# A change to a kernel

A Trainium2 kernel in raw Bass. Each change is traced through the code before it is run; then its result is given, and at the end why.

## The inputs

The reference program's inputs, by name, type and shape:

~~~text
L0_attn_x: float32 [8, 512, 256]
L0_attn_Wq: float32 [256, 256]
L0_attn_bq: float32 [256]
L0_attn_Wk: float32 [256, 256]
L0_attn_bk: float32 [256]
L0_attn_Wv: float32 [256, 256]
L0_attn_bv: float32 [256]
L0_ffn_gate_w: float32 [8, 256]
L0_ffn_gate_b: float32 [8]
L0_ffn_rms_w: float32 [8]
L0_ffn_w1: float32 [8, 256, 512]
L0_ffn_b1: float32 [8, 512]
L0_ffn_w2: float32 [8, 512, 256]
L0_ffn_b2: float32 [8, 256]
L1_attn_Wq: float32 [256, 16, 64]
L1_attn_Wkv_down: float32 [256, 64]
L1_attn_Wk_up: float32 [64, 16, 64]
L1_attn_Wv_up: float32 [64, 16, 64]
L1_attn_Wout: float32 [16, 64, 256]
L1_ffn_attention_mask: float32 [4, 1, 1024, 1024]
L1_ffn_position_ids: int32 [4, 1024]
L1_ffn_router_w: float32 [256, 1]
L1_ffn_router_b: float32 [1]
L1_ffn_wq: float32 [256, 256]
L1_ffn_wk: float32 [256, 256]
L1_ffn_wv: float32 [256, 256]
L1_ffn_wo: float32 [256, 256]
L1_ffn_w1: float32 [256, 1024]
L1_ffn_w2: float32 [1024, 256]
L1_ffn_ln1: float32 [256]
L1_ffn_ln2: float32 [256]
~~~

## The kernel

This version passes the check below. Parts that the changes do not touch are left out, as marked.

~~~python
from contextlib import ExitStack
import numpy as np
import concourse.bass as bass
from concourse import mybir
F32 = mybir.dt.float32
F16 = mybir.dt.float16
I32 = mybir.dt.int32
U32 = mybir.dt.uint32
ALU = mybir.AluOpType
ACT = mybir.ActivationFunctionType
AX = mybir.AxisListType
P = 128
BATCH, SEQ, D = 8, 512, 256
TILES = SEQ // P
KD = D // P
EXPERTS, EXPERT_HID = 8, 512
HID_TILES = EXPERTS * EXPERT_HID // P
HEADS, HEAD_DIM = 16, 16
# ... lines 19 to 22 left out
RSQRT_STEPS = 11
# ... lines 24 to 44 left out
def rsqrt_newton(dve, step, at, v, y, t):
    rsqrt_start(dve, step, at, v, y)
    for n in range(3):
        rsqrt_step(dve, step, at + 2 + 3 * n, v, y, t)
# ... lines 49 to 72 left out
def pool_variance(pool, step, at, stats, col, const, var, minus_half):
# ... lines 74 to 78 left out
    pool.tensor_tensor(squares, stats[:, :, 2], stats[:, :, 5], ALU.add).then_inc(step, 1)
# ... lines 80 to 85 left out
    pool.tensor_tensor(squares, squares, eps, ALU.add).then_inc(step, 1)
    pool.wait_ge(step, at + 8)
    pool.tensor_tensor(var, gap, squares, ALU.add).then_inc(step, 1)
    pool.wait_ge(step, at + 9)
    pool.tensor_tensor(minus_half, var, minus, ALU.mult).then_inc(step, 1)
def pool_newton(pool, step, at, const, minus_half, y, t):
    for n in range(3):
# ... lines 93 to 97 left out
        pool.tensor_tensor(t, t, const[:, 5, :], ALU.add).then_inc(step, 1)
# ... lines 99 to 110 left out
LATENT = 64
MLA_HEADS, MLA_DIM = 16, 64
# ... lines 113 to 125 left out
class LatentSources:
    def __init__(self, nc, stack, program, io):
        def sb(name, shape, dt=F32):
            return stack.enter_context(nc.sbuf_tensor(f"latent_{name}", shape, dt, side="right"))
        def sem(name):
            return program.enter_context(nc.semaphore(f"latent_{name}"))
# ... lines 132 to 137 left out
        self.down = sb("down", [P, KD, LATENT])
        self.k_in, self.v_in, self.q_in = sem("k_in"), sem("v_in"), sem("q_in")
        self.out_in, self.down_in = sem("out_in"), sem("down_in")
    def load(self, sp):
# ... lines 142 to 146 left out
        sp.dma_start(self.down[:, :, :], io["Wkv_down"].rearrange("(k p) c -> p k c", p=P)).then_inc(self.down_in, 16)
class RouterEarly:
# ... lines 149 to 151 left out
    def __init__(self, nc, stack):
        def sb(name, shape):
            return stack.enter_context(nc.sbuf_tensor(f"router_{name}", shape, F32))
# ... lines 155 to 174 left out
    def weigh(self, dve, step, at, x, col, scratch, slots):
        if at + col >= slots:
            dve.wait_ge(step, at + col - slots + 1)
# ... lines 178 to 181 left out
def expert_and_head_layers(nc, keep, x, ident, early, sources, io):
    with ExitStack() as ctx:
        def sb(name, shape, dt=F32):
            return ctx.enter_context(nc.sbuf_tensor(name, shape, dt))
        def sem(name):
            return keep.enter_context(nc.semaphore(name))
# ... lines 188 to 209 left out
        for e in range(EXPERTS):
# ... lines 211 to 213 left out
            rows = slice(e * EXPERT_HID // P, (e + 1) * EXPERT_HID // P)
            chunks.append((io["w2"][e].rearrange("(j p) d -> p j d", p=P), (EXPERT_HID // P, D),
                           w2_hi[:, rows, :], w2_lo[:, rows, :]))
        for w, lo, hi in ((io["Wq"], 0, D), (io["Wk"], D, 2 * D), (io["Wv"], 2 * D, QKV)):
# ... lines 218 to 230 left out
        def split_chunk_head(act, c):
# ... lines 232 to 237 left out
            act.activation(chunks[c][2], staged(c), ACT.Copy, scale=WS).then_inc(chunk_head, 1)
# ... lines 239 to 302 left out
        up_done = sem("up_done")
        gelu_done = sem("gelu_done")
        tail_done = sem("g_tail_done")
        down_done = sem("down_done")
# ... lines 307 to 331 left out
        HALF = TILES // 2
# ... lines 333 to 370 left out
        def pe_stage(pe, n, freed):
            odd, first, last_stage = n % 2, n == 0, n == STAGES - 1
            def up(ht):
                if ht == 0:
                    pe.wait_ge(y_split, 4 * (n + 1))
                if first and ht % (EXPERT_HID // P) == 0:
                    pe.wait_ge(chunk_tail, 2 * (ht // (EXPERT_HID // P) + 1))
                if not (first and ht < 4):
                    pe.wait_ge(gelu_done, 2 * (n * HID_TILES + ht - 3))
                cols = slice(ht * P, (ht + 1) * P)
                for k in range(KD):
                    last = split_matmul(pe, hid[:, ht % 4, :], w1_hi[:, k, cols], w1_lo[:, k, cols],
                                        y_hi[:, odd, k, :], y_lo[:, odd, k, :], k == 0, k == KD - 1)
                last.then_inc(up_done, 1)
            def down(ht):
                if ht == 0 and not first:
                    pe.wait_ge(acc_out, 2 * n)
                pe.wait_ge(tail_done, n * HID_TILES + ht + 1)
                for k in range(KD):
                    cols = slice(k * P, (k + 1) * P)
                    last = split_matmul(pe, acc[:, k, :], w2_hi[:, ht, cols], w2_lo[:, ht, cols],
                                        g_hi[:, ht % GBUF, :], g_lo[:, ht % GBUF, :],
                                        ht == 0, ht == HID_TILES - 1)
                last.then_inc(down_done, 1)
            for ht in range(AHEAD):
                up(ht)
            for ht in range(HID_TILES):
# ... lines 398 to 418 left out
                for b in range(BATCH):
                    if slot == z_slot[b] + 4:
                        pe.wait_ge(normed, TILES * (norm_of(0, b) + 1))
                        pe.wait_ge(*freed)
                        transpose_tiles(pe, y, turn, ident[:, :]).then_inc(z_turned, 1)
# ... lines 424 to 435 left out
                if ht == NEXT_AT and not last_stage:
                    pe.wait_ge(normed, TILES * (norm_of(1, n) + 1))
                    pe.wait_ge(*freed)
                    transpose_tiles(pe, y, turn, ident[:, :]).then_inc(y_turned, 1)
# ... lines 440 to 452 left out
        def copy_acc(act, n):
            act.wait_ge(down_done, n * HID_TILES)
# ... lines 455 to 457 left out
        def add_stage(dve, n, batch):
            dve.wait_ge(acc_turned, n)
            dve.wait_ge(gate_step, n * GATE_STEPS)
            for t in range(TILES):
                xt = x[:, batch, t, :]
                dve.scalar_tensor_tensor(xt, turn_rows[:, t, :], half_gain[:, t:t + 1], xt,
                                         ALU.mult, ALU.add).then_inc(x_added, 1)
# ... lines 465 to 468 left out
        def gate_norm(dve, n, part):
# ... lines 470 to 480 left out
            dve.tensor_reduce(ms, logit_sq[:, :, :], AX.X, ALU.add).then_inc(gate_step, 1)
            dve.wait_ge(gate_step, at + 4)
            dve.tensor_scalar(ms, ms, 1.0 / EXPERTS, F32_EPS, ALU.mult, ALU.add).then_inc(gate_step, 1)
# ... lines 484 to 496 left out
        def gate_gain(dve, n):
# ... lines 498 to 500 left out
            dve.tensor_reduce(s, logit[:, :, :], AX.X, ALU.add).then_inc(gate_step, 1)
            dve.wait_ge(gate_step, at + 1)
            dve.tensor_scalar(s, s, 1e-6, 1.0, ALU.mult, ALU.add).then_inc(gate_step, 1)
# ... lines 504 to 507 left out
        def split_turned(dve, hi, lo, turned, count, split, at):
            dve.wait_ge(turned, count)
            for k in range(KD):
                dve.tensor_copy(hi[:, k, :], turn[:, k, :]).then_inc(split, 1)
            dve.wait_ge(split, at + KD)
            for k in range(KD):
                dve.tensor_tensor(lo[:, k, :], turn[:, k, :], hi[:, k, :], ALU.subtract).then_inc(split, 1)
        def rows_qkv(dve, j, t):
            at = HEAD_STEPS * j + tile_at(t)
            dve.wait_ge(qkv_done, TILES * j + t + 1)
            dve.scalar_tensor_tensor(qk[:, :], turn[:, 0, :], 1.0 / WS, qkv_bias[:, 0:2 * D],
                                     ALU.mult, ALU.add).then_inc(head_step, 1)
            dve.scalar_tensor_tensor(v_rows[:, t, :].rearrange("p (d j) -> p d j", d=HEAD_DIM),
                                     turn[:, 1, 0:D].rearrange("p (d j) -> p d j", d=HEAD_DIM), 1.0 / WS,
                                     qkv_bias[:, 2 * D:QKV].rearrange("p (j d) -> p d j", d=HEAD_DIM),
                                     ALU.mult, ALU.add).then_inc(head_step, 1)
# ... lines 524 to 534 left out
            dve.tensor_tensor(out[:, :, :, 1], r[2], r[3], ALU.add).then_inc(head_step, 1)
        def rows_score(dve, j, t, g):
# ... lines 537 to 546 left out
            dve.tensor_reduce(score[:, row:row + GROUP, :], pr, AX.X, ALU.add).then_inc(head_step, 1)
        def half_rows(i):
            return slice(i * HALF * HEADS, (i + 1) * HALF * HEADS)
        def score_shift(dve, j, i):
            at = HEAD_STEPS * j + tile_at(HALF * (i + 1) - 1) + 16
            rows = half_rows(i)
            dve.wait_ge(head_step, at)
            dve.tensor_reduce(s_col[:, 0, rows], score[:, rows, :], AX.X, ALU.max).then_inc(head_step, 1)
# ... lines 555 to 558 left out
        def score_sum(dve, j, i):
            at = HEAD_STEPS * j + value_at(HALF * i) - 2
            rows = half_rows(i)
            dve.wait_ge(head_exp, 2 * j + i + 1)
            dve.tensor_reduce(s_col[:, 1, rows], score[:, rows, :], AX.X, ALU.add).then_inc(head_step, 1)
            dve.wait_ge(head_step, at + 1)
            dve.reciprocal(s_col[:, 2, rows], s_col[:, 1, rows]).then_inc(head_step, 1)
        def rows_values(dve, j, t, g):
# ... lines 567 to 575 left out
            dve.tensor_reduce(o_rows[:, t, g * GROUP * HEAD_DIM:(g + 1) * GROUP * HEAD_DIM].rearrange(
                "p (i d) -> p i d", d=HEAD_DIM), pr, AX.X, ALU.add).then_inc(head_step, 1)
        def add_attention(dve, j):
# ... lines 579 to 584 left out
            dve.tensor_tensor(x[:, j, :, :], x[:, j, :, :], o_rows[:, :, :], ALU.add).then_inc(head_step, 1)
# ... lines 586 to 599 left out
        def pool_stage(pool, n):
            first = n == 0
            for ht in range(HID_TILES):
                g = ht % GBUF
                pool.wait_ge(gelu_done, 2 * (n * HID_TILES + ht + 1))
                if not (first and ht < GBUF):
                    pool.wait_ge(down_done, n * HID_TILES + ht - GBUF + 1)
# ... lines 607 to 679 left out
        def act_stage(act, n):
# ... lines 681 to 683 left out
            for ht in range(HID_TILES):
                slot = n * HID_TILES + ht
                g = ht % GBUF
                act.wait_ge(up_done, n * HID_TILES + ht + 1)
                if not (first and ht < GBUF):
                    act.wait_ge(down_done, n * HID_TILES + ht - GBUF + 1)
# ... lines 690 to 700 left out
                for b in range(BATCH):
                    if due == z_slot[b] + 3:
                        apply_norm(act, norm_of(0, b), b)
                    if due == z_slot[b] + 5:
                        act.wait_ge(z_turned, b + 1)
                        for k in range(KD):
                            act.activation(z_hi[:, k, :], turn[:, k, :], ACT.Copy).then_inc(z_split, 1)
                    for i in range(2):
                        if due == piece_slot[b][SHIFT_PIECE[i]] + 3:
                            act.wait_ge(head_step, HEAD_STEPS * b + tile_at(HALF * (i + 1) - 1) + 18)
# ... lines 711 to 714 left out
                if ht == NEXT_AT + LAG + 1 and not last_stage:
                    act.wait_ge(y_turned, n + 2)
                    for k in range(KD):
                        act.activation(y_hi[:, 1 - odd, k, :], turn[:, k, :], ACT.Copy).then_inc(y_split, 1)
# ... lines 719 to 751 left out
        with nc.Block() as block:
            @block.tensor
            def _(pe):
                small_turns(pe)
                pe.wait_ge(normed, TILES)
                transpose_tiles(pe, y, turn, ident[:, :]).then_inc(y_turned, 1)
# ... lines 758 to 805 left out
ROWS = 64
TAKEN = ROWS - 1
PAIRS = BATCH // 2
ALL_TILES = BATCH * TILES
FFN = 1024
ROUTED_EXT = D + 4
SENTINEL = -3.0e38
MASK_FLOOR = -1.0e38
RMS_EPS = 1e-6
TWO_PI_PARTS = (6.28125, 0.0019350051879882812, 3.019916050561733e-07)
ROUND = 1.5 * 2.0 ** 23
class LatentWeights:
    def __init__(self, nc, stack):
        def sb(name, shape, dt=F32):
            return stack.enter_context(nc.sbuf_tensor(f"mla_{name}", shape, dt))
# ... lines 821 to 831 left out
class LatentFold:
    FIRST_BANK = 3
    def __init__(self, nc, stack, sem, ps, ident, sources, weights):
        def sb(name, shape, dt=F32):
            return stack.enter_context(nc.sbuf_tensor(f"fold_{name}", shape, dt))
        self.ps, self.ident, self.to = ps, ident, weights
        self.wq, self.wk, self.wv, self.wout = sources.wq, sources.wk, sources.wv, sources.wout
        self.down = sources.down
# ... lines 840 to 856 left out
        ps, first = self.ps, self.FIRST_BANK
# ... lines 858 to 877 left out
    def fold(self, pe, m):
# ... lines 879 to 883 left out
        for i in range(2):
            bank = self.bank(m, i)
            rows = slice(i * MLA_DIM, (i + 1) * MLA_DIM)
# ... lines 887 to 892 left out
    def turned_copies(self, act):
        for i, w in enumerate((self.wk_t, self.wv_t)):
            act.wait_ge(self.turned, i + 1)
            act.activation(w[:, :, :].rearrange("p m c -> p (m c)"), self.ps[:, self.FIRST_BANK + i, :],
                           ACT.Copy).then_inc(self.turn_out, 1)
        for n in range(4):
            act.wait_ge(self.turned, n + 3)
            act.activation(self.wq_t[:, 2 * n:2 * n + 2, :].rearrange("p m d -> p (m d)"),
                           self.ps[:, self.FIRST_BANK + (2, 3, 4, 0)[n], :], ACT.Copy).then_inc(self.turn_out, 1)
    def folded_copies(self, act, m):
# ... lines 903 to 905 left out
        for i in range(2):
            rows = slice(i * LATENT, (i + 1) * LATENT)
# ... lines 908 to 910 left out
    def constants(self, pool):
# ... lines 912 to 931 left out
        pool.tensor_scalar(self.down[:, :, :], self.down[:, :, :], WS, None, ALU.mult).then_inc(self.down_step, 1)
        pool.wait_ge(self.down_step, 1)
        for i in range(2):
            pool.tensor_copy(to.down_hi[:, :, i, :], self.down[:, :, :]).then_inc(self.down_step, 1)
# ... lines 936 to 948 left out
def routed_layer(nc, keep, tag, x, ident, early, io, out=None, sources=None, latent=None):
    with ExitStack() as ctx:
        def sb(name, shape, dt=F32):
            return ctx.enter_context(nc.sbuf_tensor(f"{tag}_{name}", shape, dt))
        def sem(name):
            return keep.enter_context(nc.semaphore(f"{tag}_{name}"))
        ps = ctx.enter_context(nc.psum_tensor(f"{tag}_ps", [P, 8, 512], F32))
        y = sb("y", [P, BATCH, TILES, ROUTED_EXT])
        one_hot = sb("one_hot", [P, PAIRS, TILES, 2, ROWS])
        slot_hot = sb("slot_hot", [P, PAIRS, TILES, P], F16)
        stay = sb("stay", [P, TILES, BATCH])
        xs = sb("xs", [P, PAIRS, ROUTED_EXT])
# ... lines 961 to 963 left out
        w1 = sb("w1", [P, KD, FFN])
        w2 = sb("w2", [P, FFN // P, D])
        ln1 = sb("ln1", [P, D])
        ln2 = sb("ln2", [P, D])
# ... lines 968 to 970 left out
        with ExitStack() as part:
            def tmp(name, shape, dt=F32):
                return part.enter_context(nc.sbuf_tensor(f"{tag}_{name}", shape, dt))
            def tsem(name):
                return keep.enter_context(nc.semaphore(f"{tag}_{name}"))
# ... lines 976 to 991 left out
            fold = LatentFold(nc, part, tsem, ps, ident, sources, latent) if latent is not None else None
# ... lines 993 to 999 left out
            with nc.Block() as block:
                @block.sync
                def _(sp):
# ... lines 1003 to 1005 left out
                    sp.dma_start(w1[:, :, :], io["w1"].rearrange("(k p) n -> p k n", p=P)).then_inc(weights_in, 16)
                    sp.dma_start(w2[:, :, :], io["w2"].rearrange("(f p) n -> p f n", p=P)).then_inc(weights_in, 16)
                    sp.dma_start(ln1[:, :], io["ln1"].partition_broadcast(P)).then_inc(weights_in, 16)
                    sp.dma_start(ln2[:, :], io["ln2"].partition_broadcast(P)).then_inc(weights_in, 16)
# ... lines 1010 to 1026 left out
                def _(dve):
# ... lines 1028 to 1036 left out
                    dve.tensor_scalar(flat_w, flat_w, early.bias[:, 0:1], None, ALU.add).then_inc(weigh_step, 1)
# ... lines 1038 to 1072 left out
                    dve.tensor_tensor_scan(cum, ones_row, taken, 0.0, ALU.mult, ALU.add).then_inc(pick_step, 1)
# ... lines 1074 to 1076 left out
                    dve.tensor_scalar(slot, slot, -1.0, None, ALU.add).then_inc(pick_step, 1)
# ... lines 1078 to 1082 left out
                def _(pe):
                    pe.transpose(ps[:, 1, 0:16], early.pos_rows_f[:, :], ident[0:16, 0:16]).then_inc(cols_turned, 1)
# ... lines 1085 to 1087 left out
                    for t in range(TILES):
                        last = pe.transpose(ps[0:BATCH, 0, t * P:(t + 1) * P], w_col[:, :, t], ident[:, :])
                    last.then_inc(rows_turned, 1)
                    if fold is not None:
                        for m in range(FOLDS_EARLY):
                            fold.fold(pe, m)
                    pe.wait_ge(pick_step, 2 + 2 * (ROWS // 8) + 9)
                    for i, r in ((0, 5), (1, 3)):
                        for t in range(TILES):
                            at = 64 * i + t * BATCH
                            last = pe.transpose(ps[:, 2, at:at + BATCH], row[:, r, t * P:(t + 1) * P],
                                                ident[0:BATCH, 0:BATCH])
                    last.then_inc(cols_turned, 1)
                    if fold is not None:
# ... lines 1102 to 1104 left out
                def _(act):
                    if fold is not None:
                        fold.turned_copies(act)
                    for b in range(BATCH):
                        if b == early.BATCHES:
                            act.wait_ge(norm_step, COLUMNS_AT)
                        if fold is not None and b >= BATCH - FOLDS_EARLY:
                            fold.folded_copies(act, b - BATCH + FOLDS_EARLY)
                        for t in range(TILES):
                            col = TILES * b + t
                            act.activation(y[:, b, t, 0:D], x[:, b, t, :], ACT.Identity, bias=shift[:, col:col + 1],
                                           scale=rstd[:, col:col + 1])
                    if fold is not None:
# ... lines 1118 to 1124 left out
        h_t = sb("h_t", [P, KD, PAIRS * P])
        col = sb("col", [P, 4, PAIRS])
# ... lines 1127 to 1133 left out
        s = sb("s", [P, 2, HEADS, ROWS])
# ... lines 1135 to 1138 left out
        x1 = sb("x1", [P, PAIRS, D])
        gel = qk_t[:, :, :, :].rearrange("p r a n -> p (r a n)").rearrange("p (f n) -> p f n", f=FFN // P)
        proc = s[:, 0, :, :].rearrange("p h c -> p (h c)").rearrange("p (r d) -> p r d", r=PAIRS)
        proc_hi = sb("proc_hi", [P, PAIRS, D], F16)
        proc_lo = sb("proc_lo", [P, PAIRS, D], F16)
# ... lines 1144 to 1153 left out
        rms_step = sem("rms_step")
        h_turned = sem("h_turned")
        h_out = sem("h_out")
# ... lines 1157 to 1166 left out
        s_step = sem("s_step")
# ... lines 1168 to 1174 left out
        ot_out = sem("ot_out")
        wo_done = sem("wo_done")
        x1_out = sem("x1_out")
        up_done = sem("up_done")
        gel_out = sem("gel_out")
        down_done = sem("down_done")
        proc_step = sem("proc_step")
        put_done = sem("put_done")
# ... lines 1183 to 1201 stand in the diff
            n = PAIRS * HEAD_DIM // 2
            a, k, r = ang[:, 0, :], ang[:, 1, :], ang[:, 2:4, :]
            dve.tensor_tensor(a.rearrange("p (r i) -> p r i", r=PAIRS),
                              xs[:, :, D + 1:D + 2].to_broadcast([P, PAIRS, HEAD_DIM // 2]),
                              inv_freq[:, :].unsqueeze(1).to_broadcast([P, PAIRS, HEAD_DIM // 2]),
                              ALU.mult).then_inc(ang_step, 1)
            at = 1
            for i, quarter in enumerate((0.0, 0.25)):
                dve.wait_ge(ang_step, at)
                dve.tensor_scalar(k, a, float(1.0 / (2.0 * np.pi)), quarter, ALU.mult, ALU.add).then_inc(ang_step, 1)
                dve.wait_ge(ang_step, at + 1)
                dve.tensor_scalar(k, k, ROUND, None, ALU.add).then_inc(ang_step, 1)
                dve.wait_ge(ang_step, at + 2)
                dve.tensor_scalar(k, k, ROUND, None, ALU.subtract).then_inc(ang_step, 1)
                src = a
                for m, part in enumerate(TWO_PI_PARTS):
                    dve.wait_ge(ang_step, at + 3 + m)
                    dve.scalar_tensor_tensor(r[:, i, :], k, -part, src, ALU.mult, ALU.add).then_inc(ang_step, 1)
                    src = r[:, i, :]
                dve.wait_ge(ang_step, at + 6)
                dve.tensor_scalar(r[:, i, :], r[:, i, :], float(np.pi / 2) * i, float(np.float32(np.pi)) * (1 - 1e-7),
                                  ALU.add, ALU.min).then_inc(ang_step, 1)
                dve.wait_ge(ang_step, at + 7)
                dve.tensor_scalar(r[:, i, :], r[:, i, :], -float(np.float32(np.pi)) * (1 - 1e-7), None,
                                  ALU.max).then_inc(ang_step, 1)
                at += 8
        ANG_STEPS = 1 + 16
        QK_BANK = (3, 4, 5, 6)
# ... lines 1230 to 1236 stand in the diff
                    last = pe.matmul(ps[i * ROWS:(i + 1) * ROWS, 3 + pr, 0:ROUTED_EXT],
                                     one_hot[:, pr, t, i, :], y[:, 2 * pr + i, t, :],
                                     start=(t == 0), stop=(t == TILES - 1))
            last.then_inc(gathered, 1)
        def turn_hot(pe, pr):
            for t in range(TILES):
                last = pe.transpose(ps[:, (7, 0)[pr % 2], t * P:(t + 1) * P],
                                    one_hot[:, pr, t, :, :].rearrange("p i r -> p (i r)"), ident[:, :])
            last.then_inc(hot_turned, 1)
        def project_values(pe, pr):
            for k in range(KD):
                last = pe.matmul(ps[:, V_BANK[pr], (pr % 2) * D:(pr % 2 + 1) * D], h_t[:, k, pr * P:(pr + 1) * P],
                                 wqkv[:, k, 2 * D:QKV], start=(k == 0), stop=(k == KD - 1))
            last.then_inc(v_done, 1)
        def project_qk(pe, pr):
            for k in range(KD):
                last = pe.matmul(ps[:, QK_BANK[pr], :], h_t[:, k, pr * P:(pr + 1) * P], wqkv[:, k, 0:2 * D],
                                 start=(k == 0), stop=(k == KD - 1))
            last.then_inc(qk_done, 1)
        def turn_mask(pe, pr):
# ... lines 1257 to 1259 left out
            for t in range(TILES):
                last = pe.transpose(ps[:, 1, t * P:(t + 1) * P], mask_rows[:, pr, t * P:(t + 1) * P], ident[:, :])
# ... lines 1262 to 1271 left out
        def turn_qk(pe, pr):
# ... lines 1273 to 1279 left out
            for a in range(2):
                for m in range(BLOCKS):
                    last = pe.transpose(ps[:, TURN_BANK[pr][a], m * P:(m + 1) * P],
                                        qk[:, pr % 2, a, m, :, :].rearrange("p c d -> p (c d)"), ident[:, :])
            last.then_inc(qk_turned, 1)
        def scores(pe, pr):
            if pr == 0:
                pe.wait_ge(rot_step, 8 * PAIRS)
            else:
                pe.wait_ge(s_step, 6 * (pr - 1) + 4)
            pe.wait_ge(qkt_out, 2 * (pr + 1))
            for m in range(BLOCKS):
                for i in range(2):
                    toks = slice(i * ROWS, (i + 1) * ROWS)
                    for c in range(4):
                        rows = slice(32 * c, 32 * c + HEAD_DIM)
                        last = pe.matmul(ps[toks, S_BANK + c, m * ROWS:(m + 1) * ROWS],
                                         qk_t[rows, pr, m, toks], qk_t[rows, pr, BLOCKS + m, toks],
                                         start=True, stop=True)
            last.then_inc(s_done, 1)
        def turn_p(pe, pr):
# ... lines 1301 to 1303 left out
            else:
                pe.wait_ge(x1_out, pr - 1)
            for m in range(8):
                last = pe.transpose(ps[:, TURN_BANK[pr][m // 4], (m % 4) * P:(m % 4 + 1) * P],
                                    s[:, pr % 2, 2 * m:2 * m + 2, :].rearrange("p h c -> p (h c)"), ident[:, :])
            last.then_inc(p_turned, 1)
        def values(pe, pr):
            pe.wait_ge(p_out, 2 * (pr + 1))
            for i in range(2):
                for m in range(8):
                    last = pe.matmul(ps[i * ROWS:(i + 1) * ROWS, TURN_BANK[pr][0], m * 32:(m + 1) * 32],
                                     p_t[:, pr % 2, m, i * ROWS:(i + 1) * ROWS],
# ... lines 1316 to 1318 left out
        def turn_o(pe, pr):
            pe.wait_ge(o_out, pr + 1)
            for k in range(KD):
                last = pe.transpose(ps[:, TURN_BANK[pr][1], k * P:(k + 1) * P], o[:, pr % 2, k * P:(k + 1) * P], ident[:, :])
            last.then_inc(o_turned, 1)
        def project(pe, pr):
            pe.wait_ge(ot_out, pr + 1)
            for k in range(KD):
# ... lines 1327 to 1332 stand in the diff
            src = ps[:, QK_BANK[pr], :].rearrange("p (h two i) -> p h two i", two=2, i=half)
            cos = rope[:, 1, pr, :].unsqueeze(1).to_broadcast(wide)
            sin = rope[:, 0, pr, :].unsqueeze(1).to_broadcast(wide)
            r = [rot[:, m, :].rearrange("p (h i) -> p h i", i=half) for m in range(4)]
            dve.wait_ge(qk_done, pr + 1)
            if pr > 0:
                dve.wait_ge(rot_step, 8 * pr)
            if pr >= 2:
                dve.wait_ge(qk_turned, pr - 1)
            for m, (a, table) in enumerate(((0, cos), (1, sin), (0, sin), (1, cos))):
                dve.tensor_tensor(r[m], src[:, :, a, :], table, ALU.mult).then_inc(rot_step, 1)
            dve.wait_ge(rot_step, 8 * pr + 4)
            for a in range(2):
                own = slice(a * HEADS, (a + 1) * HEADS)
# ... lines 1347 to 1349 left out
                dve.tensor_tensor(out[:, :, :, half:2 * half], parts[2], parts[3], ALU.add).then_inc(rot_step, 1)
# ... lines 1351 to 1354 left out
        def mask_own(dve, pr):
            dve.wait_ge(mask_picked, pr + 1)
            for i in range(2):
                own = slice(i * ROWS, (i + 1) * ROWS)
                dve.tensor_copy(mask_sel[own, pr, :], ps[own, 2, own]).then_inc(mask_done, 1)
        def softmax_shift(dve, pr):
            at = 6 * pr
            sv, mx = s[:, pr % 2, :, :], s_col[:, pr % 2, 0, :]
            dve.wait_ge(s_done, pr + 1)
            if pr >= 2:
                dve.wait_ge(p_turned, pr - 1)
            for c in range(4):
                dve.scalar_tensor_tensor(sv[:, c * BLOCKS:(c + 1) * BLOCKS, :],
                                         ps[:, S_BANK + c, 0:BLOCKS * ROWS].rearrange("p (h c) -> p h c", c=ROWS), 0.25,
                                         mask_sel[:, pr, :].unsqueeze(1).to_broadcast([P, BLOCKS, ROWS]),
                                         ALU.mult, ALU.add).then_inc(s_step, 1)
            dve.wait_ge(s_step, at + 4)
            dve.tensor_reduce(mx, sv, AX.X, ALU.max).then_inc(s_step, 1)
            dve.wait_ge(s_step, at + 5)
            dve.tensor_scalar(mx, mx, -1.0, None, ALU.mult).then_inc(s_step, 1)
        def divide(dve, pr):
            total, inv = (s_col[:, pr % 2, m, :] for m in (1, 2))
            dve.wait_ge(s_exp, pr + 1)
            dve.reciprocal(inv, total).then_inc(sum_step, 1)
            dve.wait_ge(o_done, pr + 1)
            dve.wait_ge(sum_step, pr + 1)
            dve.tensor_tensor(o[:, pr % 2, :].rearrange("p (h d) -> p h d", d=HEAD_DIM),
                              ps[:, TURN_BANK[pr][0], 0:D].rearrange("p (h d) -> p h d", d=HEAD_DIM),
                              inv.unsqueeze(2).to_broadcast([P, HEADS, HEAD_DIM]),
                              ALU.mult).then_inc(o_out, 1)
        def add_selected(dve, pr):
            dve.wait_ge(wo_done, pr + 1)
            dve.tensor_tensor(x1[:, pr, :], ps[:, TURN_BANK[pr][0], D:2 * D], xs[:, pr, 0:D], ALU.add).then_inc(x1_out, 1)
        with nc.Block() as block:
# ... lines 1389 to 1396 left out
                                            in_offset=bass.IndirectOffsetOnAxis(ap=mask_idx[:, pr:pr + 1], axis=0)
                                            ).then_inc(mask_in[pr], 16)
            @block.sync
            def _(sp):
                if out is not None:
                    for b in range(BATCH):
                        sp.wait_ge(put_out, b + 1)
                        sp.dma_start(out[b].rearrange("(t p) d -> p t d", p=P), x[:, b]).then_inc(x_out, 16)
# ... lines 1405 to 1412 stand in the diff
                    last.then_inc(h_turned, 1)
                for pr in range(PAIRS):
                    pe.wait_ge(hot_step, 2 * (pr + 1))
                    select(pe, pr)
                for pr in range(PAIRS):
# ... lines 1418 to 1424 stand in the diff
                for pr in range(PAIRS):
                    project_values(pe, pr)
                for piece, pr in ((project_qk, 0), (turn_mask, 0), (project_qk, 1), (pick_mask, 0), (turn_mask, 1),
                                  (project_qk, 2), (pick_mask, 1), (turn_mask, 2), (project_qk, 3), (turn_qk, 0),
# ... lines 1429 to 1466 stand in the diff
                    dve.tensor_tensor(one_hot[:, b // 2, :, b % 2, :],
                                      iota_row[:, :].unsqueeze(1).to_broadcast([P, TILES, ROWS]),
                                      slot_col[:, :, b:b + 1].to_broadcast([P, TILES, ROWS]),
                                      ALU.is_equal).then_inc(hot_step, 1)
                for pr in range(PAIRS):
                    dve.wait_ge(gathered, pr + 1)
                    dve.tensor_copy(xs[:, pr, :], ps[:, 3 + pr, 0:ROUTED_EXT]).then_inc(sel_out, 1)
# ... lines 1474 to 1482 stand in the diff
                for piece, pr in ((mask_floor, 0), (rotate, 0), (mask_own, 0), (mask_floor, 1), (rotate, 1),
                                  (mask_own, 1), (mask_floor, 2), (mask_own, 2), (mask_floor, 3), (rotate, 2),
                                  (mask_own, 3), (rotate, 3)):
                    piece(dve, pr)
                dve.wait_ge(mask_done, 2 * PAIRS)
# ... lines 1488 to 1510 stand in the diff
                    dve.wait_ge(proc_step, 4 * pr + 2)
                    dve.tensor_copy(proc_hi[:, pr, :], proc[:, pr, :]).then_inc(proc_step, 1)
# ... lines 1513 to 1532 stand in the diff
                                   ps[:, (7, 0)[pr % 2], :], ACT.Copy).then_inc(hot_out, 1)
                def value_blocks(pr):
                    act.wait_ge(v_done, 2 * (pr // 2 + 1))
                    for i in range(2):
                        own = ps[i * ROWS:(i + 1) * ROWS, V_BANK[pr], (pr % 2) * D:(pr % 2 + 1) * D].rearrange(
                            "p (m h d) -> p m h d", m=8, h=2)
                        for c in range(2):
                            act.activation(v_blk[c * ROWS:(c + 1) * ROWS, 2 * pr + i, :, c, :], own[:, :, c, :],
                                           ACT.Copy).then_inc(v_out, 1)
                def qk_copy(pr):
                    act.wait_ge(qk_turned, pr + 1)
                    for a in range(2):
                        act.activation(qk_t[:, pr, a * BLOCKS:(a + 1) * BLOCKS, :].rearrange("p m n -> p (m n)"),
                                       ps[:, TURN_BANK[pr][a], :], ACT.Copy).then_inc(qkt_out, 1)
                def exponential(pr):
                    act.wait_ge(s_step, 6 * (pr + 1))
# ... lines 1549 to 1553 left out
                def p_copy(pr):
                    act.wait_ge(p_turned, pr + 1)
                    for m in range(2):
                        act.activation(p_t[:, pr % 2, 4 * m:4 * m + 4, :].rearrange("p m n -> p (m n)"),
                                       ps[:, TURN_BANK[pr][m], :], ACT.Copy).then_inc(p_out, 1)
                def o_copy(pr):
                    act.wait_ge(o_turned, pr + 1)
                    act.activation(o_t[:, pr % 2, :, :].rearrange("p k n -> p (k n)"), ps[:, TURN_BANK[pr][1], 0:D],
# ... lines 1562 to 1568 stand in the diff
                act.wait_ge(zeroed, 1)
                for pr in range(PAIRS):
# ... lines 1571 to 1582 stand in the diff
            return ctx.enter_context(nc.sbuf_tensor(f"mla_{name}", shape, dt))
        def sem(name):
            return keep.enter_context(nc.semaphore(f"mla_{name}"))
        ps = ctx.enter_context(nc.psum_tensor("mla_ps", [P, 8, 512], F32))
        a_hi, a_lo, b_hi, b_lo = latent.a_hi, latent.a_lo, latent.b_hi, latent.b_lo
        down_hi, down_lo = latent.down_hi, latent.down_lo
        ident_b, block_q, block_k = latent.ident_b, latent.block_q, latent.block_k
        spread, norm_const = latent.spread, latent.norm_const
# ... lines 1591 to 1667 left out
        def stream(engine, step):
# ... lines 1669 to 1671 left out
            with engine.Fori(0, (BATCH - 2) // 2) as two:
                for i in range(2):
                    for h in range(H):
                        step(engine, 2 * two + (1 + i), (1 + i) % 2, h)
# ... lines 1676 to 1689 left out
        def tensor_step(pe, b, slot, h):
# ... lines 1691 to 1763 left out
            if exists(b):
# ... lines 1765 to 1773 left out
                for t in range(TILES):
                    out = ps[:, own_bank, t * P:]
                    cols = slice(KEY_AT[t], KEY_AT[t] + SEQ - t * P)
                    hi, lo = p_hi[:, h % 2, cols], p_lo[:, h % 2, cols]
# ... lines 1778 to 1845 left out
        def vector_step(dve, b, slot, h):
# ... lines 1847 to 1858 left out
            if exists(before) and OUTPUT_AT <= h < OUTPUT_AT + TILES:
# ... lines 1860 to 1862 left out
                dve.scalar_tensor_tensor(xt, ps[:, other_bank, 0:D], 1.0 / WS, xt, ALU.mult,
                                         ALU.add).then_inc(x_added, 1)
# ... lines 1865 to 1902 left out
            if exists(after) and h == VALUE_AT:
                dve.wait_ge(lat_turned, after + 1)
                src = ps[:, 6, :].rearrange("p (t c) -> p t c", t=TILES)[:, :, 0:LATENT]
                dve.tensor_copy(val_hi[:, 1 - slot, :, 0:LATENT], src).then_inc(val_out, 1)
# ... lines 1907 to 1931 left out
        def scalar_step(act, b, slot, h):
# ... lines 1933 to 1939 left out
            if exists(after) and h in TURN_AT:
                k = TURN_AT.index(h)
                act.wait_ge(y_turned, KD * after + k + 1)
                act.activation(y_hi[:, 1 - slot, k, :], ps[:, 6, :], ACT.Copy).then_inc(y_split, 1)
            if exists(before) and SPREAD_AT <= h < SPREAD_AT + MLA_PAIRS:
                m = h - SPREAD_AT
                act.wait_ge(scaled, MLA_PAIRS * before + m + 1)
                act.activation(o_hi[:, m, :], o[:, 1 - slot, m, :], ACT.Copy).then_inc(o_head, 1)
            if exists(b):
# ... lines 1949 to 1952 left out
                rows = slice((h % 2) * LATENT, (h % 2 + 1) * LATENT)
                act.activation(sum_row[:, i, :], ps[LATENT:LATENT + 1, own_bank, :], ACT.Copy).then_inc(pv_out, 1)
                act.activation(o[rows, slot, h // 2, :], ps[0:LATENT, own_bank, :], ACT.Copy).then_inc(pv_out, 1)
# ... lines 1956 to 2014 left out
def macaron_kernel(nc, io, out):
    with ExitStack() as ctx:
        x = ctx.enter_context(nc.sbuf_tensor("x", [P, BATCH, TILES, D], F32))
        ident = ctx.enter_context(nc.sbuf_tensor("ident", [P, P], F32))
        early = RouterEarly(nc, ctx)
        ident_set = ctx.enter_context(nc.semaphore("ident_set"))
        with nc.Block() as block:
            @block.gpsimd
            def _(pool):
                pool.memset(ident[:, :], 0.0).then_inc(ident_set, 1)
# ... lines 2025 to 2075 left out
~~~

## The check

Each version is built for the chip and then run in the instruction-level simulator with its race detector on. The run must end, and the outputs must be finite and agree with the reference within bounds. A version can fail by a data race, a semaphore race, a deadlock, NaN or inf, wrong values, a read of memory that it has not written, or a refusal by the build. The simulator fills memory that was never written with NaN and refuses most reads of bytes that still belong to an earlier tile.

## Change 1, to the kernel above

~~~diff
--- before.py
+++ after.py
@@ -1183,19 +1183,23 @@
         passed = sem("passed")
         x_out = sem("x_out")
         put_out = sem("put_out")
+        HALF = PAIRS // 2
+        HALF_COLS = HALF * P
         RMS_STEPS = 2 * PAIRS + 1 + RSQRT_STEPS + PAIRS
-        def rms_square(dve, call, pr, src):
-            at = call * RMS_STEPS + 2 * pr
+        HALF_STEPS = 2 * HALF + 1 + RSQRT_STEPS + HALF
+        def half_at(a):
+            return RMS_STEPS + a * HALF_STEPS
+        def rms_square(dve, at, pr, src):
             dve.tensor_tensor(sq[:, pr, :], src[:, pr, :], src[:, pr, :], ALU.mult).then_inc(rms_step, 1)
             dve.wait_ge(rms_step, at + 1)
             dve.tensor_reduce(col[:, 0, pr:pr + 1], sq[:, pr, :], AX.X, ALU.add).then_inc(rms_step, 1)
-        def rms_scale(dve, call, src, gain):
-            at = call * RMS_STEPS + 2 * PAIRS
+        def rms_scale(dve, at, lo, hi, src, gain):
+            c = [col[:, i, lo:hi] for i in range(3)]
             dve.wait_ge(rms_step, at)
-            dve.tensor_scalar(col[:, 0, :], col[:, 0, :], 1.0 / D, RMS_EPS, ALU.mult, ALU.add).then_inc(rms_step, 1)
-            rsqrt_newton(dve, rms_step, at + 1, col[:, 0, :], col[:, 1, :], col[:, 2, :])
+            dve.tensor_scalar(c[0], c[0], 1.0 / D, RMS_EPS, ALU.mult, ALU.add).then_inc(rms_step, 1)
+            rsqrt_newton(dve, rms_step, at + 1, c[0], c[1], c[2])
             dve.wait_ge(rms_step, at + 1 + RSQRT_STEPS)
-            for pr in range(PAIRS):
+            for pr in range(lo, hi):
                 dve.scalar_tensor_tensor(h[:, pr, :], src[:, pr, :], col[:, 1, pr:pr + 1], gain[:, :],
                                          ALU.mult, ALU.mult).then_inc(rms_step, 1)
         def angles(dve):
@@ -1230,7 +1234,13 @@
         V_BANK = (7, 7, 0, 0)
         TURN_BANK = ((7, 0), (1, 2), (7, 0), (1, 2))
         S_BANK = 3
-        PUT_BANK = (2, 4, 6, 0)
+        H_BANK, UP_BANK, DOWN_BANK = (3, 2), (4, 0), (6, 7)
+        PUT_BANK = (3, 5, 3, 5, 0, 3, 5, 0)
+        PUT_FREE = (0, 0, 1, 2, 0, 3, 4, 5)
+        def up_slot(a, f):
+            return ps[:, UP_BANK[a] + f % 4 // 2, f % 2 * HALF_COLS:(f % 2 + 1) * HALF_COLS]
+        def half_cols(a):
+            return slice(a * HALF_COLS, (a + 1) * HALF_COLS)
         def select(pe, pr):
             for i in range(2):
                 for t in range(TILES):
@@ -1327,6 +1337,43 @@
                 last = pe.matmul(ps[:, TURN_BANK[pr][0], D:2 * D], o_t[:, pr % 2, k, :], wo[:, k, :],
                                  start=(k == 0), stop=(k == KD - 1))
             last.then_inc(wo_done, 1)
+        def turn_half(pe, a):
+            pe.wait_ge(rms_step, half_at(a + 1))
+            if a == 0:
+                pe.wait_ge(s_step, 6 * (PAIRS - 1) + 4)
+            for k in range(KD):
+                for i in range(HALF):
+                    at = k * HALF_COLS + i * P
+                    last = pe.transpose(ps[:, H_BANK[a], at:at + P], h[:, HALF * a + i, k * P:(k + 1) * P], ident[:, :])
+            last.then_inc(h_turned, 1)
+        def up(pe, a, part):
+            pe.wait_ge(h_out, KD + KD * (a + 1))
+            for f in range(4 * part, 4 * part + 4):
+                if f >= 4:
+                    pe.wait_ge(gel_out, FFN // P * a + f - 3)
+                for k in range(KD):
+                    last = pe.matmul(up_slot(a, f), w1[:, k, f * P:(f + 1) * P], h_t[:, k, half_cols(a)],
+                                     start=(k == 0), stop=(k == KD - 1))
+                last.then_inc(up_done, 1)
+        def down(pe, a, i):
+            for f in range(FFN // P):
+                if i == 0:
+                    pe.wait_ge(gel_out, FFN // P * a + f + 1)
+                pr = HALF * a + i
+                last = pe.matmul(ps[:, DOWN_BANK[a], i * D:(i + 1) * D], gel[:, f, pr * P:(pr + 1) * P],
+                                 w2[:, f, :], start=(f == 0), stop=(f == FFN // P - 1))
+            last.then_inc(down_done, 1)
+        def put(pe, b):
+            pr, i = b // 2, b % 2
+            pe.wait_ge(proc_step, 4 * max(pr + 1, HALF * (pr // HALF + 1) if i == 1 else 0))
+            if PUT_FREE[b] > 0:
+                pe.wait_ge(put_out, PUT_FREE[b])
+            rows = slice(i * ROWS, (i + 1) * ROWS)
+            for t in range(TILES):
+                out = ps[:, PUT_BANK[b] + t // 2, (t % 2) * D:(t % 2 + 1) * D]
+                pe.matmul(out, slot_hot[rows, pr, t, :], proc_hi[rows, pr, :], start=True, stop=False)
+                last = pe.matmul(out, slot_hot[rows, pr, t, :], proc_lo[rows, pr, :], start=False, stop=True)
+            last.then_inc(put_done, 1)
         def rotate(dve, pr):
             half = HEAD_DIM // 2
             wide = [P, 2 * HEADS, half]
@@ -1405,8 +1452,8 @@
                     sp.wait_ge(x_out, 16 * BATCH)
             @block.tensor
             def _(pe):
-                def turn_h(call, count):
-                    pe.wait_ge(rms_step, count)
+                def turn_h():
+                    pe.wait_ge(rms_step, RMS_STEPS)
                     for k in range(KD):
                         for pr in range(PAIRS):
                             last = pe.transpose(ps[:, 1 + k, pr * P:(pr + 1) * P], h[:, pr, k * P:(k + 1) * P], ident[:, :])
@@ -1418,7 +1465,7 @@
                     if pr >= 2:
                         pe.wait_ge(hot_out, pr - 1)
                     turn_hot(pe, pr)
-                turn_h(0, RMS_STEPS)
+                turn_h()
                 pe.wait_ge(h_out, 2)
                 pe.wait_ge(weights_in, 16 * 9)
                 pe.wait_ge(hot_out, PAIRS)
@@ -1429,38 +1476,26 @@
                                   (pick_mask, 2), (turn_mask, 3), (pick_mask, 3), (turn_qk, 1), (turn_qk, 2),
                                   (scores, 0), (turn_qk, 3), (scores, 1), (turn_p, 0), (values, 0), (scores, 2),
                                   (turn_p, 1), (turn_o, 0), (values, 1), (project, 0), (scores, 3), (turn_o, 1),
-                                  (turn_p, 2), (project, 1), (values, 2), (turn_p, 3), (turn_o, 2), (values, 3),
-                                  (project, 2), (turn_o, 3), (project, 3)):
+                                  (turn_p, 2), (project, 1), (values, 2), (turn_half, 0), (turn_p, 3), (turn_o, 2),
+                                  (values, 3)):
                     piece(pe, pr)
-                turn_h(1, 2 * RMS_STEPS)
-                pe.wait_ge(h_out, 4)
-                for f in range(FFN // P):
-                    if f >= 4:
-                        pe.wait_ge(gel_out, f - 3)
-                    for k in range(KD):
-                        last = pe.matmul(ps[:, 2 + f % 4, :], w1[:, k, f * P:(f + 1) * P], h_t[:, k, :],
-                                         start=(k == 0), stop=(k == KD - 1))
-                    last.then_inc(up_done, 1)
-                for pr in range(PAIRS):
-                    for f in range(FFN // P):
-                        if pr == 0:
-                            pe.wait_ge(gel_out, f + 1)
-                        last = pe.matmul(ps[:, (6, 7, 0, 1)[pr], 0:D], gel[:, f, pr * P:(pr + 1) * P],
-                                         w2[:, f, :], start=(f == 0), stop=(f == FFN // P - 1))
-                    last.then_inc(down_done, 1)
-                for b in range(BATCH):
-                    pr, i = b // 2, b % 2
-                    pe.wait_ge(proc_step, 4 * max(pr + 1, 2 if b == 2 else 0))
-                    if b == 3:
-                        pe.wait_ge(proc_step, 4 * PAIRS)
-                    if b >= 4:
-                        pe.wait_ge(put_out, b - 3)
-                    rows = slice(i * ROWS, (i + 1) * ROWS)
-                    for t in range(TILES):
-                        out = ps[:, PUT_BANK[b % 4] + t // 2, (t % 2) * D:(t % 2 + 1) * D]
-                        pe.matmul(out, slot_hot[rows, pr, t, :], proc_hi[rows, pr, :], start=True, stop=False)
-                        last = pe.matmul(out, slot_hot[rows, pr, t, :], proc_lo[rows, pr, :], start=False, stop=True)
-                    last.then_inc(put_done, 1)
+                up(pe, 0, 0)
+                project(pe, 2)
+                turn_o(pe, 3)
+                up(pe, 0, 1)
+                project(pe, 3)
+                down(pe, 0, 0)
+                down(pe, 0, 1)
+                turn_half(pe, 1)
+                up(pe, 1, 0)
+                up(pe, 1, 1)
+                put(pe, 0)
+                put(pe, 1)
+                down(pe, 1, 0)
+                put(pe, 2)
+                down(pe, 1, 1)
+                for b in range(3, BATCH):
+                    put(pe, b)
             @block.vector
             def _(dve):
                 for b in range(BATCH):
@@ -1474,9 +1509,9 @@
                     dve.tensor_scalar(mask_idx[:, pr:pr + 1], ps[:, 3 + pr, D + 2:D + 3], 2.0, None,
                                       ALU.mult).then_inc(sel_out, 1)
                     dve.wait_ge(sel_out, 2 * pr + 1)
-                    rms_square(dve, 0, pr, xs[:, :, 0:D])
+                    rms_square(dve, 2 * pr, pr, xs[:, :, 0:D])
                 dve.wait_ge(weights_in, 16 * 9)
-                rms_scale(dve, 0, xs[:, :, 0:D], ln1)
+                rms_scale(dve, 2 * PAIRS, 0, PAIRS, xs[:, :, 0:D], ln1)
                 angles(dve)
                 dve.wait_ge(sin_done, 1)
                 dve.wait_ge(zeroed, 2)
@@ -1488,23 +1523,21 @@
                 dve.memset(mask_sel[:, :, TAKEN:ROWS], SENTINEL).then_inc(mask_done, 1)
                 dve.wait_ge(mask_done, 2 * PAIRS + 1)
                 dve.wait_ge(rot_step, 8 * PAIRS)
-                for piece, pr in ((softmax_shift, 0), (softmax_shift, 1), (divide, 0), (softmax_shift, 2),
-                                  (divide, 1), (add_selected, 0), (softmax_shift, 3), (add_selected, 1),
-                                  (divide, 2), (divide, 3), (add_selected, 2), (add_selected, 3)):
-                    piece(dve, pr)
-                    if piece is add_selected:
-                        dve.wait_ge(x1_out, pr + 1)
-                        rms_square(dve, 1, pr, x1)
-                rms_scale(dve, 1, x1, ln2)
-                for b in range(BATCH):
+                def add_and_square(pr):
+                    add_selected(dve, pr)
+                    dve.wait_ge(x1_out, pr + 1)
+                    rms_square(dve, half_at(pr // HALF) + 2 * (pr % HALF), pr, x1)
+                def scale_half(a):
+                    rms_scale(dve, half_at(a) + 2 * HALF, HALF * a, HALF * (a + 1), x1, ln2)
+                def pass_by(b):
                     for t in range(TILES):
                         xt = x[:, b, t, :]
                         dve.scalar_tensor_tensor(xt, y[:, b, t, 0:D], stay[:, t, b:b + 1], xt,
                                                  ALU.mult, ALU.add).then_inc(passed, 1)
-                for pr in range(PAIRS):
+                def processed(pr):
                     dve.wait_ge(down_done, pr + 1)
-                    dve.tensor_tensor(proc[:, pr, :], ps[:, (6, 7, 0, 1)[pr], 0:D], x1[:, pr, :],
-                                      ALU.add).then_inc(proc_step, 1)
+                    dve.tensor_tensor(proc[:, pr, :], ps[:, DOWN_BANK[pr // HALF], (pr % HALF) * D:(pr % HALF + 1) * D],
+                                      x1[:, pr, :], ALU.add).then_inc(proc_step, 1)
                     dve.wait_ge(proc_step, 4 * pr + 1)
                     dve.tensor_scalar(proc[:, pr, :], proc[:, pr, :], xs[:, pr, D:D + 1], None,
                                       ALU.mult).then_inc(proc_step, 1)
@@ -1513,20 +1546,59 @@
                     dve.wait_ge(proc_step, 4 * pr + 3)
                     dve.tensor_tensor(proc_lo[:, pr, :], proc[:, pr, :], proc_hi[:, pr, :],
                                       ALU.subtract).then_inc(proc_step, 1)
-                for b in range(BATCH):
+                def put_back(b):
                     dve.wait_ge(put_done, b + 1)
                     dve.wait_ge(passed, TILES * (b + 1))
-                    two = PUT_BANK[b % 4]
+                    two = PUT_BANK[b]
                     dve.scalar_tensor_tensor(x[:, b, :, :].rearrange("p t d -> p (t d)"),
                                              ps[:, two:two + 2, :].rearrange("p a n -> p (a n)"), 0.5,
                                              x[:, b, :, :].rearrange("p t d -> p (t d)"),
                                              ALU.mult, ALU.add).then_inc(put_out, 1)
+                softmax_shift(dve, 0)
+                softmax_shift(dve, 1)
+                divide(dve, 0)
+                softmax_shift(dve, 2)
+                divide(dve, 1)
+                add_and_square(0)
+                softmax_shift(dve, 3)
+                add_and_square(1)
+                scale_half(0)
+                divide(dve, 2)
+                pass_by(0)
+                divide(dve, 3)
+                add_and_square(2)
+                add_and_square(3)
+                scale_half(1)
+                for b in (1, 2, 3):
+                    pass_by(b)
+                processed(0)
+                processed(1)
+                put_back(0)
+                put_back(1)
+                pass_by(4)
+                pass_by(5)
+                put_back(2)
+                pass_by(6)
+                pass_by(7)
+                processed(2)
+                processed(3)
+                for b in range(3, BATCH):
+                    put_back(b)
             @block.scalar
             def _(act):
-                def h_copy(call):
-                    act.wait_ge(h_turned, call + 1)
+                def h_copy():
+                    act.wait_ge(h_turned, 1)
                     for k in range(KD):
                         act.activation(h_t[:, k, :], ps[:, 1 + k, :], ACT.Copy).then_inc(h_out, 1)
+                def half_copy(a):
+                    act.wait_ge(h_turned, 2 + a)
+                    for k in range(KD):
+                        act.activation(h_t[:, k, half_cols(a)], ps[:, H_BANK[a], half_cols(k)],
+                                       ACT.Copy).then_inc(h_out, 1)
+                def gelu(a, part):
+                    for f in range(4 * part, 4 * part + 4):
+                        act.wait_ge(up_done, FFN // P * a + f + 1)
+                        act.activation(gel[:, f, half_cols(a)], up_slot(a, f), ACT.Gelu_apprx_tanh).then_inc(gel_out, 1)
                 def hot_copy(pr):
                     act.wait_ge(hot_turned, pr + 1)
                     act.activation(slot_hot[:, pr, :, :].rearrange("p t n -> p (t n)"),
@@ -1562,7 +1634,7 @@
                                    ACT.Copy).then_inc(ot_out, 1)
                 for pr in range(PAIRS):
                     hot_copy(pr)
-                h_copy(0)
+                h_copy()
                 act.wait_ge(ang_step, ANG_STEPS)
                 act.activation(rope[:, :, :, :].rearrange("p c r i -> p (c r i)"),
                                ang[:, 2:4, :].rearrange("p c n -> p (c n)"), ACT.Sin).then_inc(sin_done, 1)
@@ -1571,12 +1643,14 @@
                     value_blocks(pr)
                 for piece, pr in ((qk_copy, 0), (qk_copy, 1), (qk_copy, 2), (exponential, 0), (qk_copy, 3), (p_copy, 0),
                                   (exponential, 1), (p_copy, 1), (o_copy, 0), (exponential, 2), (o_copy, 1),
-                                  (p_copy, 2), (exponential, 3), (p_copy, 3), (o_copy, 2), (o_copy, 3)):
+                                  (p_copy, 2), (exponential, 3), (half_copy, 0), (p_copy, 3), (o_copy, 2)):
                     piece(pr)
-                h_copy(1)
-                for f in range(FFN // P):
-                    act.wait_ge(up_done, f + 1)
-                    act.activation(gel[:, f, :], ps[:, 2 + f % 4, :], ACT.Gelu_apprx_tanh).then_inc(gel_out, 1)
+                gelu(0, 0)
+                o_copy(3)
+                gelu(0, 1)
+                half_copy(1)
+                gelu(1, 0)
+                gelu(1, 1)
 def latent_attention_layer(nc, keep, x, ident, early, latent):
     with ExitStack() as ctx:
         def sb(name, shape, dt=F32):
~~~

### Trace

1. Hunks in order.
- Hunk 1 adds `HALF`=2, `HALF_COLS`=256, `HALF_STEPS` and `half_at`. `rms_square` and `rms_scale` now take a base count, and `rms_scale` also a column range of `col` (`rms_step`, `sq`, `h`).
- Hunk 2 adds `H_BANK`, `UP_BANK`, `DOWN_BANK`, a new `PUT_BANK`, `PUT_FREE`, `up_slot` and `half_cols`.
- Hunk 3 adds the PE pieces `turn_half`, `up`, `down` and `put`.
- Hunks 4 to 6 make `turn_h` single-use and interleave the PE order.
- Hunks 7 and 8 reorder DVE: add/square, scale by half, pass_by, processed, put_back.
- Hunks 9 to 11 add ACT `half_copy` and `gelu` and reorder the ACT list.

2. Counts on `rms_step`. RMS_STEPS = 8+1+11+4 = 24 and HALF_STEPS = 4+1+11+2 = 18, so `half_at` gives 24, 42, 60. The first layer norm uses bases 0, 2, 4, 6, then 8, and ends at 24, where `turn_h` waits. Pair 0 starts at 24 and waits for 25. Pair 1 starts at 26. `scale_half(0)` starts at 28, calls rsqrt at 29, waits for 40 and ends at 42. Pair 2 starts at 42, `scale_half(1)` at 46, end 60. `turn_half(0)` waits for 42 and `turn_half(1)` for 60. All agree. The body of `rsqrt_start` is left out; its operands are now [P, 2] slices of the same fp32 tile.

3. Does `turn_half(0)` overwrite scores still being read in bank 3? It waits `s_step` 6*3+4 = 22, the fourth fused read of `softmax_shift(3)`. Those four reads cover banks 3 to 6, so banks 4, 5 and 6 are free for `up(0,·)` and `down(0,·)` too.

4. `half_copy(a)` reads `ps[:, H_BANK[a], half_cols(k)]`, columns 0:256 and 256:512, matching `at = k * HALF_COLS + i * P`. Old `h_t` readers precede the transposes on PE. `h_out` goes 2, 4, 6; `up` waits `KD + KD * (a + 1)` = 4, then 6.

5. Can the three queues lock up? `turn_half(0)` needs `scale_half(0)`, which needs `wo_done` 2 from `project(1)`, earlier on PE, fed by `o_copy(1)`, earlier on ACT. ACT `half_copy(0)` stands after `exponential(3)`, so `turn_p(3)` is not starved. `divide(2)` needs `values(2)`, before `turn_half(0)`. `project(2)` needs `o_copy(2)`, ahead of `gelu(0,0)`. `turn_o(3)` needs `divide(3)`, which needs `values(3)`. `up(0,1)` at f=4 needs `gel_out` 1 and at f=7 needs 4, both from `gelu(0,0)`; `o_copy(3)` has its `turn_o(3)` before `up(0,1)`. `turn_half(1)` needs only `project(3)` through DVE. DVE `put_back(2)` needs `put(2)`, which needs `proc_step` 8 and `put_out` 1, both already produced. There is no cycle.

6. Reuse of banks 0, 1, 2 and 7. `turn_half(1)` writes bank 2, last read by `o_copy(3)`, covered by `ot_out` 4 in `project(3)`. `up(1,·)` writes banks 0 and 1: bank 0 was read by `o_copy(2)` (`ot_out` 3), bank 1 by `add_selected(3)`, which lies before count 60. `down(1,·)` writes bank 7, whose columns D:2D were read by `add_selected(2)`, also before 60.

7. `put` by hand. b=0 uses banks 3,4 after `proc_step` 4. b=1 uses 5,6 and waits 8, so both reads of bank 6 are over. b=2 waits `put_out` 1, b=3 waits 2. b=4 uses 0,1 after `proc_step` 12, which implies all sixteen `gel_out`. b=5 waits 3, b=6 waits 4, b=7 waits 5. Each names the previous user of its banks.

8. Aliases. `gel` overlays `qk_t`, whose last reader is `scores(3)`, before any `up` on PE. `proc` overlays `s[:, 0]`, last read by `turn_p(2)`, before `down_done` 1. `passed` rises in batch order, 4 per batch, and `put_back(b)` waits `TILES * (b + 1)`.

9. Who touches a bank while PE writes its other half? `up_slot(0, f)` puts f=0 in bank 4 columns 0:256 and f=1 in bank 4 columns 256:512. PE finishes f=0 and does `last.then_inc(up_done, 1)`. The loop goes straight on to f=1, since only `if f >= 4:` waits. ACT meanwhile passes `act.wait_ge(up_done, ... + 1)` and reads `up_slot(0, 0)` in bank 4. Bytes differ, bank and all four quadrants are the same. The old code used `ps[:, 2 + f % 4, :]`, a full bank per f, so four banks rotated.

10. Does any line order those two? For f=1 to 3, none. At f=4 the wait is `gel_out` 1: gelu f=0 is done, while gelu f=1 may still read bank 4 as PE writes its first half. At f=5 the wait is 2, while gelu f=2 reads bank 5 and PE is in bank 4; that one is clear. In `up(1,0)`, f=1 against gelu of f=0 repeats the case in bank 0. The Trainium skill's PSUM page says a TensorE write and a ScalarE read in one bank and quadrant collide even at disjoint columns, and asks for guarding by bank, not address.

11. Is overlap only theoretical? ACT is already at `gelu(0,0)` once `o_copy(2)` is done, or arrives soon after. PE has eight back-to-back matmuls of 256 columns, so f=1 streams exactly when the read of f=0 may begin. Nothing orders them on any schedule.

12. Same pattern in `down`: both i share `DOWN_BANK[a]`. `processed(2)` waits `down_done` 3 and reads bank 7 columns 0:256, while `down(1,1)` may write 256:512. `put(2)` between them does not wait for `processed(2)`. By contrast `value_blocks` waits `2 * (pr // 2 + 1)`, holding the read back until both halves of a shared bank are written.

13. Weighing: counts, reuse by bytes, aliases and queue order all close. What stays open is shared-bank access between PE and ACT in `up`/`gelu`, met first at f=1 of half 0, then between PE and DVE in `down`/`processed`. Values would still be right if only bytes were compared, so the alternative is a pass. The forecast is a PSUM bank conflict reported as a race.

Verdict before the run: it fails with a data race (chance of passing: 36 in 100).

### Result

The version failed with a data race.

~~~text
PsumBankConflict: PSUM bank conflict (core 0): Activation READ(routed1_ps) and the earlier PE WRITE(routed1_ps) both use PSUM bank 4, partitions 0-31, and nothing orders them: the earlier instruction is PE instruction #7484 and engine Activation is only synchronized with PE instructions through #7482.
Prior Instruction I-16862 :  PE Matmult out=[dt.float32@routed1_ps_set+2304:[[4096, 128], [1, 256]]] in=[dt.float32@routed1_h_t_set+512:[[1024, 128], [1, 256]], dt.float32@routed1_w1_set+1152:[[2048, 128], [1, 128]]] start_tensor_calc=False stop_tensor_calc=True tile_size=(128, 128) tile_position=(0, 0)  update:S[routed1_up_done]++1
Current Instruction I-17575 : ACT Activation wait:S[routed1_up_done]>=1 out=[dt.float32@routed1_qk_t_set:[[4096, 128], [1, 256]]] in=[dt.float32@routed1_ps_set+2048:[[4096, 128], [1, 256]], 0, 1, 0] func=ActivationFunctionType.Gelu_apprx_tanh  update:S[routed1_gel_out]++1
~~~

## Trying a fix

Step 9 found this: the message's PE #7484 ends f=1 at ps+2304, bank 4, while the Gelu read at +2048 waits only routed1_up_done>=1, reaching #7482. Each up slot needs its own bank and matching gel_out wait; step 12's down bank needs both halves written before reading.

~~~diff
--- before.py
+++ after.py
@@ -1239,5 +1239,5 @@
         PUT_FREE = (0, 0, 1, 2, 0, 3, 4, 5)
         def up_slot(a, f):
-            return ps[:, UP_BANK[a] + f % 4 // 2, f % 2 * HALF_COLS:(f % 2 + 1) * HALF_COLS]
+            return ps[:, UP_BANK[a] + f % 2, 0:HALF_COLS]
         def half_cols(a):
             return slice(a * HALF_COLS, (a + 1) * HALF_COLS)
@@ -1350,6 +1350,6 @@
             pe.wait_ge(h_out, KD + KD * (a + 1))
             for f in range(4 * part, 4 * part + 4):
-                if f >= 4:
-                    pe.wait_ge(gel_out, FFN // P * a + f - 3)
+                if f >= 2:
+                    pe.wait_ge(gel_out, FFN // P * a + f - 1)
                 for k in range(KD):
                     last = pe.matmul(up_slot(a, f), w1[:, k, f * P:(f + 1) * P], h_t[:, k, half_cols(a)],
@@ -1536,5 +1536,5 @@
                                                  ALU.mult, ALU.add).then_inc(passed, 1)
                 def processed(pr):
-                    dve.wait_ge(down_done, pr + 1)
+                    dve.wait_ge(down_done, HALF * (pr // HALF + 1))
                     dve.tensor_tensor(proc[:, pr, :], ps[:, DOWN_BANK[pr // HALF], (pr % HALF) * D:(pr % HALF + 1) * D],
                                       x1[:, pr, :], ALU.add).then_inc(proc_step, 1)
~~~

Gelu f and matmul f+1 now use different banks, and matmul f waits for gelu f-2, the previous reader of its bank. The new waits of up(0, 0) are met by gelu(0, 0), which stands before o_copy(3), so no cycle appears. Vector waits for down_done 2 or 4, and neither down(0, 1) nor down(1, 1) needs a later Vector result. The remaining risk is another fault hidden behind this one, perhaps resting on a left-out line; a pass is likelier. Chance of passing: 85 in 100.

The patched version passed the check.

The run confirms that a bank per neighbouring slot, with `f - 1`, passes; it does not test the `processed` wait alone, and the patched version was not run on a chip. It cures the fault. It gives up lookahead: two slots in flight per half instead of four, and `processed(0)` and `processed(2)` wait for both halves of their bank. By the printed code the packed banks could also be kept: `gelu` would wait until both slots of its bank are written, as `value_blocks` does, and `up` would wait until both were read before reusing the bank. That was not run.

## Why change 1 failed

The rule is on the Trainium skill's PSUM page: two engines must not use one bank and quadrant at once, disjoint columns included. Before the change each of four `f` had a whole bank with `f - 3`, and `down` had one bank per pair. A chip would be harmed where the accesses overlap: the page reports `PSUM_COLLISION`, wrong read data and status 1004.

The trace in hindsight. The trace's forecast was right, and steps 9 and 10 decided it.

Step 1, "Hunks 7 and 8 reorder DVE", is false: `put_back` and the new DVE order stand in hunk 9. Step 10, of f=5, "that one is clear", falls short: the pair with gelu f=2 is clear, but f=5 writes bank 4 while gelu f=4 may read it after `up_done` 5.

Step 12's second fault is real by the code and likely would also be reported if reached. The patched version lacks it, since `processed` waits for 2 or 4. Step 2 leaves `rsqrt_start` unseen; the patched version's pass suggests that its [P, 2] operands are sound.

To carry over. When a change packs two matmul outputs into one PSUM bank, check whether a read of either half can run while PE writes the other, on first use and on reuse of the bank, comparing by bank and quadrant and not by columns.
